# A change to a kernel

A Trainium2 kernel in raw Bass. Each change is traced through the code before it is run; then its result is given, and at the end why.

## The kernel

This version passes the check below. Parts that the changes do not touch are left out, as marked.

~~~python
import math
from contextlib import ExitStack
import concourse.bass as bass
from concourse import mybir
F32 = mybir.dt.float32
F16 = mybir.dt.float16
BF16 = mybir.dt.bfloat16
I32 = mybir.dt.int32
ALU = mybir.AluOpType
ACT = mybir.ActivationFunctionType
AX_X = mybir.AxisListType.X
ds = bass.ds
P = 128
BANK = 512
EXPONENT_BITS = 0x7F800000
EXP_UP = 15
LOG_UP = EXP_UP * math.log(2.0)
HALF_TOP = 14
def attention_pair_kernel(nc, x, wf, bf, wg, bg, wh, bh, gamma0, wq, bq, wk, bk, wv, bv, gamma1, out):
    B, H, W, C = x.shape
    N = H * W
    CK = wf.shape[1]
    T = N // P
    C1 = C + 1
    NQ = N // BANK
    CH = 2 * BANK
    NCH = N // CH
    BPC = CH // P
    KS = 9 * CK
    KM = KS + 3
    MROW = 64
    GFW = 2 * CK
    PW = GFW + C
    VW = C + 1
    TR = BANK // P
    RND = T // TR
    RT = T // BPC
    ATN = N // BANK
    ATS = T * ATN
    U0 = 8
    U1 = 2 * NCH
    RING = 4
    LAG0 = 5
    LAG1 = 7
    STEPS0, STEPS1 = NCH * T, T * NCH
    TURN = 8
    HIGH = [{"act": [0, 1, 2, 4, 5, 6], "pool": [3, 7]}, {"act": [0, 1, 4, 5], "pool": [2, 6]}]
    LOW = [{"dve": [0, 2, 4], "pool": [1, 3, 5, 6, 7]}, {"pool": [0, 1, 2, 4, 5, 6]}]
    WHOLE = 3
    DVE_BEHIND = 1
    FREE_ST, FREE_A, FREE_E0, FREE_S1, FREE_E1 = 2, 2, U0, 2, U1
    FREE_LOW = RING
    FREE = 1
    EARLY = U0 // 4
    MROW_AFTER = 2
    TILES = BPC * ATN
    LINED_UP = T // U0 - 1
# ... lines 58 to 61 left out
    with ExitStack() as ctx:
        def sb(name, shape, dt):
            return ctx.enter_context(nc.sbuf_tensor(name, shape, dt))
        def sem(name):
            return ctx.enter_context(nc.semaphore(name))
        score_banks = ctx.enter_context(nc.psum_tensor("score_banks", [P, 4, BANK], F32))
        sum_banks = ctx.enter_context(nc.psum_tensor("sum_banks", [P, 4, BANK], F32))
# ... lines 69 to 115 left out
        v_scaled = sb("v_scaled", [P, 2, NCH, C], F32)
# ... lines 117 to 130 left out
        chunk_w = sb("chunk_w", [P, 2, NCH], F32)
# ... lines 132 to 134 left out
        inv_sum1 = sb("inv_sum1", [P, 2], F32)
        norm_w = sb("norm_w", [P, 2, NCH], F32)
# ... lines 137 to 139 left out
        xt_ps, xt_act, xt_dve = ([sem(f"{n}_{layer}") for layer in range(2)] for n in ("xt_ps", "xt_act", "xt_dve"))
        pj_ps, pj_act, pj_dve = sem("pj_ps"), sem("pj_act"), sem("pj_dve")
# ... lines 142 to 149 left out
        qk_ps, high_done, low_done = sem("qk_ps"), sem("high_done"), sem("low_done")
# ... lines 151 to 154 left out
        high_by = {"act": sem("high_by_act"), "pool": sem("high_by_pool")}
        low_by = {"dve": sem("low_by_dve"), "pool": sem("low_by_pool")}
        v_abs_ready, v_top_ready = ([sem(f"{n}_{layer}") for layer in range(2)] for n in ("v_abs_ready", "v_top_ready"))
        h_scale_ready = sem("h_scale_ready")
        h_scaled_ready, h_high_ready, h_low_ready = sem("h_scaled_ready"), sem("h_high_ready"), sem("h_low_ready")
        v_split_ready = sem("v_split_ready")
        pool_go = sem("pool_go")
        block = ctx.enter_context(nc.Block())
        N_W = 14
        def wait_x_tr(eng, image, layer):
            eng.wait_ge(xt_act[layer], (image + 1) * RT)
            eng.wait_ge(xt_dve[layer], (image + 1) * RT)
        def loads(image, early=False):
            return image + 1 if early else image * 2
        g_cols = g_tr[:, :, :].rearrange("k a n -> k (a n)")
        g_blocks = g_stack[:, :, :, :].rearrange("p a t c -> p (a t) c")
        def place(chunk):
            return chunk % (2 * NCH)
        def half_of_blocks(r, odd):
            return x_tr[0:C, r * CH:(r + 1) * CH].rearrange("c (k a n) -> c k a n", a=2, n=P)[:, :, odd, :]
        def part_done(table, sems, layer, image, t, u):
# ... lines 176 to 180 left out
            return sems[by], image * ((n[0] * STEPS0 + n[1] * STEPS1) // TURN) + before + t * n[layer] + rank
        def wait_high(eng, layer, image, t, u):
            eng.wait_ge(*part_done(HIGH, high_by, layer, image, t, u))
        def wait_low(eng, layer, image, t, u):
            done, count = part_done(LOW, low_by, layer, image, t, u)
            eng.wait_ge(done, count + FREE_LOW)
        def split_high(copy, slot, u):
            return copy(e_high[:, slot, :], probs[:, u % RING, :])
        def split_low(subtract, slot, u):
            return subtract(e_low[:, slot, :], probs[:, u % RING, :], e_high[:, slot, :], ALU.subtract)
        @block.sync
        def _(sp):
            def load(image, first_block):
                sp.dma_start(x_in[:, first_block:first_block + T, :], x_t[image]).then_inc(x_loaded, 16)
            for col, w_, b_ in ((0, wg, bg), (CK, wf, bf), (GFW, wh, bh)):
                n = w_.shape[1]
                sp.dma_start(w0[0:C, col:col + n], w_).then_inc(w_in, 16)
                sp.dma_start(w0[C:C1, col:col + n], b_.unsqueeze(0)).then_inc(w_in, 16)
            load(0, 0)
            for k, w_, b_ in ((0, wq, bq), (1, wk, bk)):
                sp.dma_start(w1[0:C, k, :], w_).then_inc(w_in, 16)
                sp.dma_start(w1[C:C1, k, :], b_.unsqueeze(0)).then_inc(w_in, 16)
            sp.dma_start(w1v[0:C, :], wv).then_inc(w_in, 16)
            sp.dma_start(w1v[C:C1, :], bv.unsqueeze(0)).then_inc(w_in, 16)
            sp.dma_start(gammas[:, 0:1], gamma0.partition_broadcast(P)).then_inc(w_in, 16)
            sp.dma_start(gammas[:, 1:2], gamma1.partition_broadcast(P)).then_inc(w_in, 16)
            sp.wait_ge(xt_ps[0], RT)
            load(1 % B, 0)
            sp.wait_ge(xt_ps[0], 2 * RT)
            load(0, BPC)
            with sp.Fori(0, B) as image:
                ahead, following = (image + 2) % B, (image + 1) % B
                sp.wait_ge(x_mid_ready, image * NCH + NCH - 1 + FREE)
                load(ahead, 0)
                sp.wait_ge(xt_ps[1], (image + 1) * RT)
                load(following, BPC)
                for j in range(NCH):
                    cols = slice(j * CH, (j + 1) * CH)
                    for part, done in ((k_high, high_done), (k_low, low_done)):
                        sp.wait_ge(done, 2 * (image * NQ + (j + 1) * (CH // BANK)))
                        sp.dma_start(part[0:C, cols], part[C:P, cols]).then_inc(k_copied[j], 16)
                for j in range(NCH):
                    sp.wait_ge(y_ready, image * NCH + j + 1 + FREE)
                    sp.dma_start(out_t[image, :, j * BPC:(j + 1) * BPC, :],
                                 x_mid[:, j * BPC:(j + 1) * BPC, :]).then_inc(y_stored, 16)
            sp.wait_ge(x_loaded, (3 + 2 * B) * 16)
            sp.wait_ge(y_stored, 16 * (NCH * B + FREE))
        @block.gpsimd
        def _(pool):
            nc.gpsimd.memset(ident[:], 0.0).then_inc(ident_zero, 1)
            pool.wait_ge(ident_zero, 1)
            nc.gpsimd.affine_select(out=ident[:], in_=ident[:], compare_op=ALU.not_equal, fill=1.0, base=0,
                                    pattern=[[-1, P]], channel_multiplier=1).then_inc(ident_f, 1)
            pool.wait_ge(ident_f, 1)
            nc.gpsimd.tensor_copy(ident_b[:], ident[:]).then_inc(ident_ready, 1)
            nc.gpsimd.memset(g_stack[:], 0.0).then_inc(const_ready, 1)
# ... lines 237 to 254 left out
            def largest_value(image, layer):
                pool.wait_ge(v_abs_ready[layer], image + 1)
                pool.sem_inc(pool_go, 1)
                nc.gpsimd.partition_all_reduce(v_top[:, layer:layer + 1], v_abs[:, layer:layer + 1], P,
                                               bass.bass_isa.ReduceOp.max).then_inc(v_top_ready[layer], 1)
            def split(layer, image, t, u):
# ... lines 261 to 263 left out
                if high:
                    pool.wait_ge(*((exp0_done, step + 1 + FREE_ST) if layer == 0 else (exp1_done, step + 1 + FREE_S1)))
                    pool.wait_ge(pv0_done if layer == 0 else pv1_done, step + 1)
                    pool.sem_inc(pool_go, 1)
                    split_high(lambda o, i: nc.gpsimd.tensor_scalar(o, i, 1.0, 0.0, ALU.mult, ALU.add), u, u
                               ).then_inc(high_by["pool"], 1)
                if low:
                    wait_high(pool, layer, image, t, u)
                    split_low(nc.gpsimd.tensor_tensor, u, u).then_inc(low_by["pool"], 1)
            def steps1(image, t):
                for u in range(U1):
                    split(1, image, t, u)
            def stack_g(image, par):
                for k in range(3):
                    pool.wait_ge(piece_ready, image * 3 + k + 1)
                    dst = g_stack[:, par, :, 3 * CK * k:3 * CK * (k + 1)].rearrange("p t (r c) -> p t r c", r=3)
                    src = piece[k][:, :, 0:CK].unsqueeze(2).to_broadcast([P, T, 3, CK])
                    one = ones_b[:, :].unsqueeze(2).unsqueeze(3).to_broadcast([P, T, 3, CK])
                    nc.gpsimd.tensor_tensor(dst, src, one, ALU.mult).then_inc(g_stacked, 1)
            def low_values(image, par, r):
                blocks = slice(r * BPC, (r + 1) * BPC)
                pool.wait_ge(h_high_ready, image * NCH + r + 1)
                nc.gpsimd.tensor_tensor(h_low[:, par, blocks, :], proj[:, blocks, GFW:PW],
                                        h_high[:, par, blocks, 0:C], ALU.subtract).then_inc(h_low_ready, 1)
# ... lines 288 to 292 left out
            with pool.Fori(0, B) as image:
                def steps0(q, t):
                    for u in range(U0):
                        split(0, image, q * (T // U0) + t, u)
                def residual(q):
                    pool.wait_ge(x_loaded, 16 * (2 * image + 3))
                    pool.wait_ge(y_stored, (image * NCH + FREE) * 16)
                    pool.wait_ge(att0_ready, image * NCH + q + 1 + FREE)
                    nc.gpsimd.tensor_tensor(x_mid[:, ds(q * BPC, BPC), :], att0[:, :, :],
                                            x_in[:, ds(q * BPC + BPC, BPC), :], ALU.add).then_inc(x_mid_ready, 1)
# ... lines 303 to 316 left out
                    low_values(image + 2, par, r)
                with pool.Fori(0, T // 2) as t:
                    steps1(image, t)
        @block.tensor
        def _(pe):
            def transposes(image, layer, src):
                for r in range(RT):
                    if layer == 1:
                        pe.wait_ge(x_mid_ready, image * NCH + r + 1 + FREE)
                    for k in range(BPC // 2):
                        t = r * BPC + 2 * k
                        mm = nc.tensor.transpose(score_banks[:, r, k * P:(k + 1) * P],
                                                 src[:, t:t + 2, :].rearrange("p a c -> p (a c)"), ident[:, :])
                    mm.then_inc(xt_ps[layer], 1)
            def project0(image, early):
                pe.wait_ge(x_loaded, 16 * loads(image, early))
                transposes(image, 0, x_in)
                wait_x_tr(pe, image, 0)
                pe.wait_ge(h_low_ready, image * NCH + FREE)
                for r in range(RND):
                    if r >= 4:
                        pe.wait_ge(pj_act if r % 2 == 0 else pj_dve, image * (RND // 2) + (r - 4) // 2 + 1)
                    for k in range(TR):
                        t = r * TR + k
                        mm = nc.tensor.matmul(score_banks[:, r % 4, k * P:k * P + PW], x_tr[:, t * P:(t + 1) * P],
                                              w0[:, :], start=True, stop=True)
                    mm.then_inc(pj_ps, 1)
                pe.wait_ge(pj_act, (image + 1) * (RND // 2))
                pe.wait_ge(pj_dve, (image + 1) * (RND // 2))
            def transpose_stacks(image, par, rounds=range(NCH)):
                for r in rounds:
                    for src, stacked, used, ready, which in ((f_stack, f_stacked, ft_sb, ft_ps, 0),
                                                             (g_stack, g_stacked, gt_sb, gt_ps, 1)):
                        if r == 0:
                            pe.wait_ge(stacked, (image + 1) * 3)
                        if r >= 2:
                            pe.wait_ge(used, image * NCH + r - 1)
                        bank = sum_banks[0:KM, 2 * (r % 2) + which, :].bitcast(BF16)
                        rows = KM if which == 0 else KS
                        for k in range(BPC):
                            t = r * BPC + k
                            blk = src[:, t, 0:rows] if which == 0 else src[:, par, t, 0:rows]
                            mm = nc.tensor.transpose(bank[0:rows, k * P:(k + 1) * P], blk, ident_b[:, :])
                        mm.then_inc(ready, 1)
            def max_pass_tiles(ahead, blk, js):
                image, par, q = ahead
                for j in js:
                    pe.wait_ge(a_used, image * ATS + q * TILES + blk * ATN + j + 1)
                    nc.tensor.matmul(sum_banks[:, 2 + j % 2, :], g_tr[0:KS, par, ds(q * CH + blk * P, P)],
                                     f_tr[0:KS, par, j * BANK:(j + 1) * BANK], start=True, stop=True).then_inc(a_ready, 1)
            def max_rows(ahead, tiles_ahead):
                image, par, q = ahead
# ... lines 369 to 374 left out
            def scores0(image, par, q, i, u):
                step = image * NCH * T + q * T + i
                pe.wait_ge(exp0_done, step + 1)
                for h in range(2):
                    mm = nc.tensor.matmul(score_banks[:, 2 * (u % 2) + h, :], f_tr[0:KM, par, ds(i * P, P)],
# ... lines 380 to 389 left out
            def open_sums(banks):
                for j in range(banks):
                    nc.tensor.matmul(sum_banks[:, j, :], zeros[:, :],
                                     zeros[:, :].unsqueeze(1).to_broadcast([P, BANK // P, P]), start=True, stop=True,
                                     skip_group_check=True)
            def values0(image, par, q, t, u):
                t, u = t + u // U0, u % U0
                i = t * U0 + u
                wait_low(pe, 0, image, q * (T // U0) + t, u)
                products(u, lambda n: (n // 4, (n % 4) * VW), VW, VW,
                         h_high[:, par, i, :], h_low[:, par, i, :]).then_inc(pv0_done, 1)
            def pair(u):
                return range(2 * (u % 4), 2 * (u % 4) + 2)
            def first_steps0(image, par, q, behind, ahead):
                with pe.Fori(0, 1) as t:
                    first_turn0(image, par, q, behind, ahead, t)
            def first_turn0(image, par, q, behind, ahead, t):
                if behind is None:
                    pe.wait_ge(exp1_done, image * STEPS1 + FREE_S1)
# ... lines 409 to 423 left out
            def other_steps0(image, par, q, ahead, ahead2):
                def steps(t, last):
                    for u in range(U0):
                        late = last and u == MROW_AFTER + 1
                        tiles = (ahead2, u // 4, pair(u)) if last else (ahead, EARLY + t * EARLY + u // 4, pair(u))
                        scores0(image, par, q, t * U0 + u, u)
                        if not late:
                            max_pass_tiles(*tiles)
                        values0(image, par, q, t, u - LAG0)
                        if last and u == MROW_AFTER:
                            max_rows(ahead, 2 * (MROW_AFTER + 1))
                        if late:
                            pe.wait_ge(mrow_sb, image * NCH + q + 2)
                            max_pass_tiles(*tiles)
                with pe.Fori(1, LINED_UP) as t:
                    steps(t, False)
                with pe.Fori(LINED_UP, LINED_UP + 1) as t:
                    steps(t, True)
            def scores1(image, i, k, u):
                pe.wait_ge(exp1_done, image * STEPS1 + k + 1)
                for h in range(2):
                    col = (u % NCH) * CH + h * BANK
                    bank = score_banks[:, 2 * (u % 2) + h, :]
                    nc.tensor.matmul(bank, q_split[:, ds(i * P, P)], k_high[:, col:col + BANK], start=True, stop=False)
                    mm = nc.tensor.matmul(bank, q_split[:, ds(i * P, P)], k_low[:, col:col + BANK],
                                          start=False, stop=True)
                mm.then_inc(s_ready, 1)
# ... lines 451 to 462 left out
                    return
                wait_low(pe, 1, image, t, u)
                products(u, lambda n: (j, n * C), C, C, v_high[:, u // NCH, j, :],
                         v_low[:, u // NCH, j, :]).then_inc(pv1_done, 1)
            pe.wait_ge(ident_ready, 1)
            pe.wait_ge(const_ready, 10)
            pe.wait_ge(w_in, 16 * N_W)
            with pe.Fori(0, 2) as image:
                project0(image, True)
                transpose_stacks(image, image % 2)
                pe.wait_ge(ft_sb, (image + 1) * NCH)
                pe.wait_ge(gt_sb, (image + 1) * NCH)
            for chunk, blocks in ((0, BPC), (1, EARLY)):
                with pe.Fori(0, blocks) as blk:
                    max_pass_tiles((0, 0, chunk), blk, range(ATN))
            max_rows((0, 0, 0), EARLY * ATN)
            with pe.Fori(0, B) as image:
                par, next_par = image % 2, (image + 1) % 2
                first_steps0(image, par, 0, None, (image, par, 1))
                with pe.Fori(0, NCH - 2) as q:
                    other_steps0(image, par, q, (image, par, q + 1), (image, par, q + 2))
                    first_steps0(image, par, q + 1, q, (image, par, q + 2))
                other_steps0(image, par, NCH - 2, (image, par, NCH - 1), (image + 1, next_par, 0))
                first_steps0(image, par, NCH - 1, NCH - 2, (image + 1, next_par, 0))
                other_steps0(image, par, NCH - 1, (image + 1, next_par, 0), (image + 1, next_par, 1))
                for u in range(U0 - LAG0, U0):
                    values0(image, par, NCH - 1, LINED_UP, u)
                pe.wait_ge(exp0_done, (image + 1) * NCH * T + FREE_ST)
                project0(image + 2, False)
                transposes(image, 1, x_mid)
                wait_x_tr(pe, image, 1)
                for r in range(NCH):
                    for k in range(BPC):
                        t = r * BPC + k
                        mm = nc.tensor.matmul(score_banks[:, r, k * C:(k + 1) * C], x_tr[:, t * P:(t + 1) * P],
                                              w1v[:, :], start=True, stop=True)
                    mm.then_inc(v1_ps, 1)
                    if r == NCH - 2:
                        pe.wait_ge(bound_sent, image + 1)
                        nc.tensor.matmul(sum_banks[:, 0, 0:1], bound_in[:, :].to_broadcast([C1, P]), ones[:, :],
                                         start=True, stop=True).then_inc(bound_ps, 1)
                pe.wait_ge(w1s_ready, image + 1)
                pe.wait_ge(mrow_sb, (image + 1) * NCH + 1)
                pe.wait_ge(att0_ready, (image + 1) * NCH + FREE)
                pe.wait_ge(a_used, ((image + 1) * NCH + 1) * TILES + EARLY * ATN + FREE_A)
                for c in range(NQ):
                    if c < 4:
                        pe.wait_ge(v1_sb, image * NCH + c + 1)
                    else:
                        pe.wait_ge(low_done, 2 * (image * NQ + c - 3))
                    nc.tensor.matmul(score_banks[:, c % 4, :], w1s[:, :], x_tr[:, c * BANK:(c + 1) * BANK],
                                     start=True, stop=True).then_inc(qk_ps, 1)
                pe.wait_ge(low_done, 2 * (image + 1) * NQ)
                def steps1(t, first):
                    for u in range(U1):
                        if first and u < NCH:
                            pe.wait_ge(k_copied[u], 32 * (image + 1))
                        scores1(image, t * 2 + u // NCH, t * U1 + u, u)
                        if first and 0 < u <= NCH:
                            transpose_stacks(image + 2, par, [u - 1])
                        if first and u == LAG1:
                            pe.wait_ge(ft_sb, (image + 3) * NCH)
                            pe.wait_ge(gt_sb, (image + 3) * NCH)
                            open_sums(NCH)
                        if not first or u >= LAG1:
                            values1(image, t, u - LAG1)
# ... lines 529 to 534 left out
        def _(act):
            def transposed(image, layer):
                for r in range(RT):
                    act.wait_ge(xt_ps[layer], image * RT + r + 1)
                    nc.scalar.copy(half_of_blocks(r, 0), score_banks[0:C, r, :].rearrange("c (k n) -> c k n", n=P)
                                   ).then_inc(xt_act[layer], 1)
            def max_rows(chunk):
                act.wait_ge(mrow_ps, chunk + 1)
                nc.scalar.copy(g_cols[MROW:KM, ds(place(chunk) * CH, CH)].rearrange("p (a n) -> p a n", a=2),
                               sum_banks[MROW:KM, 2:4, :]).then_inc(mrow_sb, 1)
            def chunk0(image, q):
                def steps(t, last):
                    for u in range(U0):
                        step = image * NCH * T + q * T + t * U0 + u
                        act.wait_ge(st_ready, step + 1)
                        wait_low(act, 0, image, q * (T // U0) + t, u - RING)
                        nc.scalar.activation(probs[:, u % RING, :].rearrange("p (a n) -> p a n", a=2),
                                             score_banks[:, 2 * (u % 2):2 * (u % 2) + 2, :],
                                             ACT.Exp, bias=log_up[:, 0:1]).then_inc(exp0_done, 1)
                        if u in HIGH[0]["act"]:
                            act.wait_ge(exp0_done, step + 1 + FREE_ST)
                            act.wait_ge(pv0_done, step + 1)
                            split_high(nc.scalar.copy, u, u).then_inc(high_by["act"], 1)
                        if last and u == MROW_AFTER:
                            max_rows(image * NCH + q + 1)
                with act.Fori(0, LINED_UP) as t:
                    steps(t, False)
                steps(LINED_UP, True)
            def project0(image):
                transposed(image, 0)
                for r in range(0, RND, 2):
                    act.wait_ge(pj_ps, image * RND + r + 1)
                    nc.scalar.copy(proj[:, r * TR:(r + 1) * TR, 0:PW],
                                   score_banks[:, r % 4, :].rearrange("p (k n) -> p k n", k=TR)[:, :, 0:PW]
                                   ).then_inc(pj_act, 1)
            def stack_f(image):
                for k in range(3):
                    act.wait_ge(piece_ready, image * 3 + k + 1)
                    dst = f_stack[:, :, 0:KS].rearrange("p t (r k c) -> p t r k c", r=3, k=3)[:, :, :, k, :]
                    src = piece[k][:, :, CK:GFW].unsqueeze(2).to_broadcast([P, T, 3, CK])
                    nc.scalar.copy(dst, src).then_inc(f_stacked, 1)
            def transposed_f(image, par, rounds=range(NCH)):
                for r in rounds:
                    act.wait_ge(ft_ps, image * NCH + r + 1)
                    nc.scalar.copy(f_tr[0:KM, par, r * CH:(r + 1) * CH],
                                   sum_banks[0:KM, 2 * (r % 2), :].bitcast(BF16)).then_inc(ft_sb, 1)
            def scale_values(image, r):
                blocks = slice(r * BPC, (r + 1) * BPC)
                act.wait_ge(h_scale_ready, image + 1)
                nc.scalar.activation(proj[:, blocks, GFW:PW], proj[:, blocks, GFW:PW], ACT.Copy,
                                     scale=v_up[:, 0:1]).then_inc(h_scaled_ready, 1)
            def high_values(image, par, r):
                blocks = slice(r * BPC, (r + 1) * BPC)
                act.wait_ge(h_scaled_ready, image * NCH + r + 1)
                nc.scalar.copy(h_high[:, par, blocks, 0:C], proj[:, blocks, GFW:PW]).then_inc(h_high_ready, 1)
# ... lines 590 to 596 left out
                for r in range(NCH):
                    high_values(image, image % 2, r)
            max_rows(0)
            with act.Fori(0, B) as image:
                par = image % 2
                with act.Fori(0, NCH) as q:
                    chunk0(image, q)
                project0(image + 2)
                transposed(image, 1)
                stack_f(image + 2)
                for r in range(NCH):
                    act.wait_ge(v1_ps, image * NCH + r + 1)
                    nc.scalar.copy(v1[:, r * BPC:(r + 1) * BPC, :],
                                   score_banks[:, r, :].rearrange("p (k c) -> p k c", k=BPC)).then_inc(v1_sb, 1)
                for c in range(NQ):
                    act.wait_ge(qk_ps, image * NQ + c + 1)
                    for dst, rows in ((q_split, slice(0, C)), (k_high, slice(C, P))):
                        nc.scalar.copy(dst[rows, c * BANK:(c + 1) * BANK], score_banks[rows, c % 4, :]
                                       ).then_inc(high_done, 1)
                    if c % 2 == 0:
                        scale_values(image + 2, c // 2)
                    else:
                        high_values(image + 2, par, c // 2)
                def steps1(t, first):
                    for u in range(U1):
                        step = image * STEPS1 + t * U1 + u
                        act.wait_ge(bias_ready, step + 1)
                        if u % 4 == WHOLE:
                            act.wait_ge(pv1_done, step + 1)
                            dst = e_whole[:, u // 4, :]
                        else:
                            wait_low(act, 1, image, t, u - RING)
                            dst = probs[:, u % RING, :]
                        nc.scalar.activation(dst.rearrange("p (a n) -> p a n", a=2),
                                             score_banks[:, 2 * (u % 2):2 * (u % 2) + 2, :],
                                             ACT.Exp, bias=exp_bias[:, u:u + 1], scale=down[:, 0:1],
                                             accum_out=part_sum[:, u // NCH, u % NCH:u % NCH + 1]
                                             ).then_inc(exp1_done, 1)
                        if u in HIGH[1]["act"]:
                            act.wait_ge(exp1_done, step + 1 + FREE_S1)
                            act.wait_ge(pv1_done, step + 1)
                            split_high(nc.scalar.copy, u, u).then_inc(high_by["act"], 1)
                        if u % NCH == NCH - 1:
                            par = u // NCH
                            act.wait_ge(below_ready, image * T + t * 2 + par + 1)
                            nc.scalar.activation(chunk_w[:, par, :], below_max[:, par, :], ACT.Exp
                                                 ).then_inc(chunk_w_ready, 1)
                        if first and 0 < u <= NCH:
                            transposed_f(image + 2, image % 2, [u - 1])
                steps1(0, True)
                with act.Fori(1, T // 2) as t:
                    steps1(t, False)
        @block.vector
        def _(dve):
            class Chain:
                base, n = 0, 0
                def link(self, ins):
                    ins.then_inc(dve_step, 1)
                    self.n += 1
                    dve.wait_ge(dve_step, self.base + self.n)
            chain = Chain()
            nc.vector.memset(x_tr[C:C1, :], 1.0).then_inc(const_ready, 1)
            nc.vector.memset(x_abs[C:C1, :], 1.0).then_inc(const_ready, 1)
            dve.wait_ge(w_in, 16 * N_W)
            chain.link(nc.vector.tensor_reduce(w_row[:, :], w1[:, :, :], mybir.AxisListType.XY, ALU.add,
                                               apply_absolute_value=True))
            START = chain.n
            LINK_PIECES, LINK_MAX, LINK_ATT = 6, 4, 2
            LINK_BOUND, LINK_CHUNK, LINK_BELOW, LINK_W = 13, 1, 1, 5
            LINK_BLOCK = NCH * LINK_CHUNK + LINK_BELOW + LINK_W
            L0 = NCH * (LINK_MAX + LINK_ATT)
            BETWEEN = LINK_PIECES + LINK_BOUND
            PER_IMAGE = L0 + BETWEEN + T * LINK_BLOCK
            def transposed(image, layer):
                for r in range(RT):
                    dve.wait_ge(xt_ps[layer], image * RT + r + 1)
                    nc.vector.tensor_copy(half_of_blocks(r, 1), score_banks[C:P, r, :]
                                          .rearrange("c (k n) -> c k n", n=P)).then_inc(xt_dve[layer], 1)
            def block_max(chunk, blk, js):
                for j in js:
                    dve.wait_ge(a_ready, chunk * TILES + blk * ATN + j + 1)
                    nc.vector.reduce_max(tile_max[:, blk, j:j + 1], sum_banks[:, 2 + j % 2, :], AX_X
                                         ).then_inc(a_used, 1)
            def steps0(image, q, t, chunk, first_block, behind=None):
                for u in range(U0):
                    block_max(chunk, first_block + u // 4, range(2 * (u % 4), 2 * (u % 4) + 2))
                    if behind is not None and u == LAG0:
                        attention0(image, image % 2, behind)
                    for half in range(2):
                        if u - DVE_BEHIND - half in LOW[0]["dve"]:
                            low0(image, q * (T // U0) + t, u - DVE_BEHIND - half, half)
            def other_steps0(image, q):
                ahead = image * NCH + q + 1
                with dve.Fori(1, LINED_UP) as t:
                    steps0(image, q, t, ahead, EARLY + t * EARLY)
                split_max(ahead)
                steps0(image, q, LINED_UP, ahead + 1, 0)
            def low0(image, t, u, half):
                if half == 0:
                    wait_high(dve, 0, image, t, u)
                part = slice(half * BANK, (half + 1) * BANK)
                ins = nc.vector.tensor_tensor(e_low[:, u, part], probs[:, u % RING, part], e_high[:, u, part], ALU.subtract)
                if half == 1:
                    ins.then_inc(low_by["dve"], 1)
            def image_scale(image, layer, extra, gam_down):
                col = slice(layer, layer + 1)
                dve.wait_ge(v_top_ready[layer], image + 1)
                chain.link(nc.vector.tensor_scalar(v_top1[:, col], v_top[:, col], 2.0 ** -100, None, ALU.max))
                chain.link(nc.vector.tensor_scalar(v_pow2[:, col].bitcast(I32), v_top1[:, col].bitcast(I32),
                                                   EXPONENT_BITS, None, ALU.bitwise_and))
# ... lines 707 to 712 left out
                else:
                    chain.link(up_)
            def split_max(chunk):
                dve.wait_ge(a_used, (chunk + 1) * TILES + FREE_A)
                blocks = ds(place(chunk) * BPC, BPC)
                chain.link(nc.vector.reduce_max(row_max0[:, :], tile_max[:, :, :], AX_X))
# ... lines 719 to 724 left out
            def attention0(image, par, q):
                dve.wait_ge(pv0_done, image * NCH * T + (q + 1) * T + FREE_E0)
                dve.wait_ge(x_mid_ready, image * NCH + q + FREE)
                sums = sum_banks[:, 0:2, 0:4 * VW].rearrange("p a (k c) -> p a k c", c=VW)
                chain.link(nc.vector.reciprocal(inv_sum0[:, :, :], sums[:, :, :, C]))
                chain.link(nc.vector.tensor_scalar(inv_gam0[:, :, :], inv_sum0[:, :, :], gam_down0[:, ds(par, 1)], None, ALU.mult))
                nc.vector.tensor_tensor(att0[:, :, :].rearrange("p (a k) c -> p a k c", a=2), sums[:, :, :, 0:C],
                                        inv_gam0[:, :, :].unsqueeze(3).to_broadcast([P, 2, BPC // 2, C]),
                                        ALU.mult).then_inc(att0_ready, 1)
            def rebase(value):
                chain.base, chain.n = value, 0
            def project0(image):
                transposed(image, 0)
                for r in range(1, RND, 2):
                    dve.wait_ge(pj_ps, image * RND + r + 1)
                    nc.vector.tensor_copy(proj[:, r * TR:(r + 1) * TR, 0:PW],
                                          score_banks[:, r % 4, :].rearrange("p (k n) -> p k n", k=TR)[:, :, 0:PW]
                                          ).then_inc(pj_dve, 1)
            def pieces(image):
                dve.wait_ge(pj_dve, (image + 1) * (RND // 2))
                dve.wait_ge(pj_act, (image + 1) * (RND // 2))
                src = proj[:, :, 0:GFW]
                for k in range(3):
                    nc.vector.tensor_copy(piece[k][:, :, :], src).then_inc(piece_ready, 1)
                    if k < 2:
                        dve.wait_ge(piece_ready, image * 3 + k + 1)
                        chain.link(nc.vector.tensor_tensor(src, src, piece[k][:, :, :], ALU.subtract))
            def largest_h():
                nc.vector.tensor_reduce(v_abs[:, 0:1], proj[:, :, GFW:PW], mybir.AxisListType.XY, ALU.max,
                                        apply_absolute_value=True).then_inc(v_abs_ready[0], 1)
            def transposed_g(image, par, rounds=range(NCH)):
                for r in rounds:
                    dve.wait_ge(gt_ps, image * NCH + r + 1)
                    nc.vector.tensor_copy(g_tr[0:KS, par, r * CH:(r + 1) * CH],
                                          sum_banks[0:KS, 2 * (r % 2) + 1, :].bitcast(BF16)).then_inc(gt_sb, 1)
# ... lines 760 to 769 left out
            with dve.Fori(0, BPC) as blk:
                block_max(0, blk, range(ATN))
            split_max(0)
            with dve.Fori(0, EARLY) as blk:
                block_max(1, blk, range(ATN))
            START += 2 * LINK_PIECES + LINK_MAX
            with dve.Fori(0, B) as image:
                start = image * PER_IMAGE + START
                par = image % 2
                steps0(image, 0, 0, image * NCH + 1, EARLY)
                with dve.Fori(0, NCH - 1) as q:
                    rebase(start + q * (LINK_MAX + LINK_ATT))
                    other_steps0(image, q)
                    steps0(image, q + 1, 0, image * NCH + q + 2, EARLY, q)
                    assert chain.n == LINK_MAX + LINK_ATT
                rebase(start + L0 - LINK_MAX - LINK_ATT)
                other_steps0(image, NCH - 1)
                attention0(image, par, NCH - 1)
                rebase(start + L0)
                project0(image + 2)
                pieces(image + 2)
                transposed(image, 1)
                wait_x_tr(dve, image, 1)
                chain.link(nc.vector.tensor_reduce(x_abs[0:C, :], x_tr[0:C, :], AX_X, ALU.max, apply_absolute_value=True))
                nc.vector.tensor_tensor(bound_in[:, :], x_abs[:, :], w_row[:, :], ALU.mult).then_inc(bound_sent, 1)
                dve.wait_ge(bound_ps, image + 1)
                chain.link(nc.vector.tensor_scalar(bound[:, :], sum_banks[:, 0, 0:1], 2.0 ** -100, None, ALU.max))
                chain.link(nc.vector.tensor_scalar(pow2[:, :].bitcast(I32), bound[:, :].bitcast(I32), EXPONENT_BITS,
                                                   None, ALU.bitwise_and))
                chain.link(nc.vector.reciprocal(inv_pow2[:, :], pow2[:, :]))
                chain.link(nc.vector.tensor_scalar(up[:, :], inv_pow2[:, :], 2.0 ** HALF_TOP, None, ALU.mult))
                chain.link(nc.vector.tensor_scalar(down1[:, :], pow2[:, :], 2.0 ** -HALF_TOP, None, ALU.mult))
                chain.link(nc.vector.tensor_tensor(down[:, :], down1[:, :], down1[:, :], ALU.mult))
                chain.link(nc.vector.tensor_scalar(neg_down[:, :], down[:, :], -1.0, None, ALU.mult))
                nc.vector.tensor_scalar(w1s[:, :], w1[:, :, :].rearrange("p a c -> p (a c)"), up[0:C1, 0:1], None,
# ... lines 805 to 807 left out
                nc.vector.tensor_reduce(v_abs[:, 1:2], v1[:, :, :], mybir.AxisListType.XY, ALU.max,
                                        apply_absolute_value=True).then_inc(v_abs_ready[1], 1)
                image_scale(image + 2, 0, 0, gam_down0[:, ds(par, 1)])
                for c in range(NQ):
                    dve.wait_ge(high_done, 2 * (image * NQ + c + 1))
                    cols = slice(c * BANK, (c + 1) * BANK)
                    nc.vector.tensor_tensor(q_split[C:P, cols], score_banks[0:C, c % 4, :], q_split[0:C, cols],
                                            ALU.subtract).then_inc(low_done, 1)
                    nc.vector.tensor_tensor(k_low[C:P, cols], score_banks[C:P, c % 4, :], k_high[C:P, cols],
                                            ALU.subtract).then_inc(low_done, 1)
                image_scale(image, 1, -EXP_UP, gam_down1[:, :])
                assert chain.n == BETWEEN
                def weigh_chunks(i, par):
                    dve.wait_ge(chunk_w_ready, image * T + i + 1)
                    dve.wait_ge(exp1_done, image * STEPS1 + (i + 1) * NCH + FREE_S1)
                    chain.link(nc.vector.tensor_tensor_reduce(
                        out=part_scr[:, :], in0=part_sum[:, par, :], in1=chunk_w[:, par, :], scale=1.0, scalar=0.0,
                        op0=ALU.mult, op1=ALU.add, accum_out=row_sum1[:, par:par + 1]))
                    chain.link(nc.vector.reciprocal(inv_sum1[:, par:par + 1], row_sum1[:, par:par + 1]))
                    chain.link(nc.vector.tensor_scalar(norm_w[:, par, :], chunk_w[:, par, :], inv_sum1[:, par:par + 1],
                                                       v_up[:, 1:2], ALU.mult, ALU.mult))
                def weigh_values(i, par):
                    dve.wait_ge(pv1_done, image * NCH * T + i * NCH + FREE_E1 - NCH)
                    chain.link(nc.vector.tensor_tensor(v_scaled[:, par, :, :],
                                                       v1[:, i, :].unsqueeze(1).to_broadcast([P, NCH, C]),
                                                       norm_w[:, par, :].unsqueeze(2).to_broadcast([P, NCH, C]), ALU.mult))
                def split_values(par):
                    chain.link(nc.vector.tensor_copy(v_high[:, par, :, :], v_scaled[:, par, :, :]))
                    nc.vector.tensor_tensor(v_low[:, par, :, :], v_scaled[:, par, :, :], v_high[:, par, :, :],
                                            ALU.subtract).then_inc(v_split_ready, 1)
                def steps1(t, first):
                    for u in range(U1):
                        k = image * NCH * T + t * U1 + u
                        par, j = u // NCH, u % NCH
                        dve.wait_ge(s_ready, k + 1)
                        chain.link(nc.vector.reduce_max(chunk_max[:, par, j:j + 1],
                                                        score_banks[:, 2 * (u % 2):2 * (u % 2) + 2, :]
                                                        .rearrange("p a n -> p (a n)"), AX_X))
                        nc.vector.tensor_scalar(exp_bias[:, u:u + 1], chunk_max[:, par, j:j + 1], neg_down[:, 0:1],
                                                LOG_UP, ALU.mult, ALU.add).then_inc(bias_ready, 1)
                        if j == NCH - 1:
                            chain.link(nc.vector.reduce_max(row_max1[:, par:par + 1], chunk_max[:, par, :], AX_X))
                            nc.vector.tensor_scalar(below_max[:, par, :], chunk_max[:, par, :],
                                                    row_max1[:, par:par + 1], down[:, 0:1], ALU.subtract, ALU.mult
                                                    ).then_inc(below_ready, 1)
                        if first and 0 < u <= NCH:
                            transposed_g(image + 2, image % 2, [u - 1])
                        if not (first and par == 0):
                            if j == 0:
                                weigh_chunks(t * 2 + par - 1, 1 - par)
                            elif j == 1:
                                weigh_values(t * 2 + par - 1, 1 - par)
                            elif j == 2:
                                split_values(1 - par)
                main = start + L0 + BETWEEN
                rebase(main)
                steps1(0, True)
                with dve.Fori(1, T // 2) as t:
                    rebase(main + t * (2 * LINK_BLOCK) - LINK_W)
                    steps1(t, False)
                    assert chain.n == 2 * LINK_BLOCK
                rebase(start + PER_IMAGE - LINK_W)
                weigh_chunks(T - 1, 1)
                weigh_values(T - 1, 1)
                split_values(1)
                dve.wait_ge(pv1_done, (image + 1) * NCH * T + FREE_E1)
                for j in range(NCH):
                    blocks = slice(j * BPC, (j + 1) * BPC)
                    nc.vector.scalar_tensor_tensor(
                        out=x_mid[:, blocks, :].rearrange("p k c -> p (k c)"), in0=sum_banks[:, j, :],
                        scalar=gam_down1[:, :], in1=x_mid[:, blocks, :].rearrange("p k c -> p (k c)"),
                        op0=ALU.mult, op1=ALU.add).then_inc(y_ready, 1)
_INS = ['x', 'L0_conv_wf', 'L0_conv_bf', 'L0_conv_wg', 'L0_conv_bg', 'L0_conv_wh', 'L0_conv_bh', 'L0_conv_gamma',
        'L1_conv_Wq', 'L1_conv_bq', 'L1_conv_Wk', 'L1_conv_bk', 'L1_conv_Wv', 'L1_conv_bv', 'L1_conv_gamma']
def kernel(**inputs):
# ... lines 883 to 888 left out
    for name in _INS:
        a = _np.ascontiguousarray(inputs[name])
        arrays[f"in_{name}_dram"] = a
        args.append(nc.dram_tensor(f"in_{name}_dram", a.shape, _mybir.dt.from_np(a.dtype), kind="ExternalInput").ap())
    shape = tuple(inputs['x'].shape)
    args.append(nc.dram_tensor("out_0_dram", shape, _mybir.dt.float32, kind="ExternalOutput").ap())
# ... lines 895 to 898 left out
~~~

## The check

Each version is built for the chip and then run in the instruction-level simulator with its race detector on. The run must end, and the outputs must be finite and agree with the reference within bounds. A version can fail by a data race, a semaphore race, a deadlock, NaN or inf, wrong values, a read of memory that it has not written, or a refusal by the build. The simulator fills memory that was never written with NaN and refuses most reads of bytes that still belong to an earlier tile.

## Change 1, to the kernel above

~~~diff
--- before.py
+++ after.py
@@ -44,7 +44,7 @@
     LAG1 = 7
     STEPS0, STEPS1 = NCH * T, T * NCH
     TURN = 8
-    HIGH = [{"act": [0, 1, 2, 4, 5, 6], "pool": [3, 7]}, {"act": [0, 1, 4, 5], "pool": [2, 6]}]
+    HIGH = [{"act": [0, 1, 2, 4, 5, 6], "pool": [3, 7]}, {"act": [0, 2, 4, 6], "pool": [1, 5]}]
     LOW = [{"dve": [0, 2, 4], "pool": [1, 3, 5, 6, 7]}, {"pool": [0, 1, 2, 4, 5, 6]}]
     WHOLE = 3
     DVE_BEHIND = 1
@@ -161,9 +161,9 @@
         pool_go = sem("pool_go")
         block = ctx.enter_context(nc.Block())
         N_W = 14
-        def wait_x_tr(eng, image, layer):
-            eng.wait_ge(xt_act[layer], (image + 1) * RT)
-            eng.wait_ge(xt_dve[layer], (image + 1) * RT)
+        def wait_x_tr(eng, image, layer, r=RT - 1):
+            eng.wait_ge(xt_act[layer], image * RT + r + 1)
+            eng.wait_ge(xt_dve[layer], image * RT + r + 1)
         def loads(image, early=False):
             return image + 1 if early else image * 2
         g_cols = g_tr[:, :, :].rearrange("k a n -> k (a n)")
@@ -323,6 +323,7 @@
                 for r in range(RT):
                     if layer == 1:
                         pe.wait_ge(x_mid_ready, image * NCH + r + 1 + FREE)
+                        pe.wait_ge(pj_act if r % 2 == 0 else pj_dve, (image + 2) * (RND // 2) + (RND - 4 + r) // 2 + 1)
                     for k in range(BPC // 2):
                         t = r * BPC + 2 * k
                         mm = nc.tensor.transpose(score_banks[:, r, k * P:(k + 1) * P],
@@ -331,9 +332,10 @@
             def project0(image, early):
                 pe.wait_ge(x_loaded, 16 * loads(image, early))
                 transposes(image, 0, x_in)
-                wait_x_tr(pe, image, 0)
                 pe.wait_ge(h_low_ready, image * NCH + FREE)
                 for r in range(RND):
+                    if r * TR % BPC == 0:
+                        wait_x_tr(pe, image, 0, r * TR // BPC)
                     if r >= 4:
                         pe.wait_ge(pj_act if r % 2 == 0 else pj_dve, image * (RND // 2) + (r - 4) // 2 + 1)
                     for k in range(TR):
@@ -341,8 +343,6 @@
                         mm = nc.tensor.matmul(score_banks[:, r % 4, k * P:k * P + PW], x_tr[:, t * P:(t + 1) * P],
                                               w0[:, :], start=True, stop=True)
                     mm.then_inc(pj_ps, 1)
-                pe.wait_ge(pj_act, (image + 1) * (RND // 2))
-                pe.wait_ge(pj_dve, (image + 1) * (RND // 2))
             def transpose_stacks(image, par, rounds=range(NCH)):
                 for r in rounds:
                     for src, stacked, used, ready, which in ((f_stack, f_stacked, ft_sb, ft_ps, 0),
@@ -469,6 +469,8 @@
             pe.wait_ge(w_in, 16 * N_W)
             with pe.Fori(0, 2) as image:
                 project0(image, True)
+                pe.wait_ge(pj_act, (image + 1) * (RND // 2))
+                pe.wait_ge(pj_dve, (image + 1) * (RND // 2))
                 transpose_stacks(image, image % 2)
                 pe.wait_ge(ft_sb, (image + 1) * NCH)
                 pe.wait_ge(gt_sb, (image + 1) * NCH)
@@ -490,8 +492,8 @@
                 pe.wait_ge(exp0_done, (image + 1) * NCH * T + FREE_ST)
                 project0(image + 2, False)
                 transposes(image, 1, x_mid)
-                wait_x_tr(pe, image, 1)
                 for r in range(NCH):
+                    wait_x_tr(pe, image, 1, r)
                     for k in range(BPC):
                         t = r * BPC + k
                         mm = nc.tensor.matmul(score_banks[:, r, k * C:(k + 1) * C], x_tr[:, t * P:(t + 1) * P],
@@ -512,9 +514,10 @@
                         pe.wait_ge(low_done, 2 * (image * NQ + c - 3))
                     nc.tensor.matmul(score_banks[:, c % 4, :], w1s[:, :], x_tr[:, c * BANK:(c + 1) * BANK],
                                      start=True, stop=True).then_inc(qk_ps, 1)
-                pe.wait_ge(low_done, 2 * (image + 1) * NQ)
                 def steps1(t, first):
                     for u in range(U1):
+                        if first and u < 2:
+                            pe.wait_ge(low_done, 2 * ((image + 1) * NQ - 2 + 2 * u))
                         if first and u < NCH:
                             pe.wait_ge(k_copied[u], 32 * (image + 1))
                         scores1(image, t * 2 + u // NCH, t * U1 + u, u)
@@ -603,11 +606,12 @@
                     chunk0(image, q)
                 project0(image + 2)
                 transposed(image, 1)
-                stack_f(image + 2)
                 for r in range(NCH):
                     act.wait_ge(v1_ps, image * NCH + r + 1)
                     nc.scalar.copy(v1[:, r * BPC:(r + 1) * BPC, :],
                                    score_banks[:, r, :].rearrange("p (k c) -> p k c", k=BPC)).then_inc(v1_sb, 1)
+                    if r == NCH - 2:
+                        stack_f(image + 2)
                 for c in range(NQ):
                     act.wait_ge(qk_ps, image * NQ + c + 1)
                     for dst, rows in ((q_split, slice(0, C)), (k_high, slice(C, P))):
@@ -650,9 +654,13 @@
         def _(dve):
             class Chain:
                 base, n = 0, 0
-                def link(self, ins):
+                def count(self, ins):
                     ins.then_inc(dve_step, 1)
                     self.n += 1
+                def link(self, ins):
+                    self.count(ins)
+                    self.wait()
+                def wait(self):
                     dve.wait_ge(dve_step, self.base + self.n)
             chain = Chain()
             nc.vector.memset(x_tr[C:C1, :], 1.0).then_inc(const_ready, 1)
@@ -677,14 +685,21 @@
                     dve.wait_ge(a_ready, chunk * TILES + blk * ATN + j + 1)
                     nc.vector.reduce_max(tile_max[:, blk, j:j + 1], sum_banks[:, 2 + j % 2, :], AX_X
                                          ).then_inc(a_used, 1)
-            def steps0(image, q, t, chunk, first_block, behind=None):
+            def steps0(image, q, t, chunk, first_block, behind=None, start=False):
                 for u in range(U0):
                     block_max(chunk, first_block + u // 4, range(2 * (u % 4), 2 * (u % 4) + 2))
                     if behind is not None and u == LAG0:
                         attention0(image, image % 2, behind)
                     for half in range(2):
-                        if u - DVE_BEHIND - half in LOW[0]["dve"]:
-                            low0(image, q * (T // U0) + t, u - DVE_BEHIND - half, half)
+                        step = u - DVE_BEHIND - half
+                        if step % U0 in LOW[0]["dve"] and not (start and step < 0):
+                            low0(image, q * (T // U0) + t, step, half)
+            def last_lows0(image):
+                for u in range(U0, U0 + DVE_BEHIND + 1):
+                    for half in range(2):
+                        step = u - DVE_BEHIND - half
+                        if step < U0 and step in LOW[0]["dve"]:
+                            low0(image, NCH * (T // U0) - 1, step, half)
             def other_steps0(image, q):
                 ahead = image * NCH + q + 1
                 with dve.Fori(1, LINED_UP) as t:
@@ -694,6 +709,7 @@
             def low0(image, t, u, half):
                 if half == 0:
                     wait_high(dve, 0, image, t, u)
+                u = u % U0
                 part = slice(half * BANK, (half + 1) * BANK)
                 ins = nc.vector.tensor_tensor(e_low[:, u, part], probs[:, u % RING, part], e_high[:, u, part], ALU.subtract)
                 if half == 1:
@@ -776,7 +792,7 @@
             with dve.Fori(0, B) as image:
                 start = image * PER_IMAGE + START
                 par = image % 2
-                steps0(image, 0, 0, image * NCH + 1, EARLY)
+                steps0(image, 0, 0, image * NCH + 1, EARLY, start=True)
                 with dve.Fori(0, NCH - 1) as q:
                     rebase(start + q * (LINK_MAX + LINK_ATT))
                     other_steps0(image, q)
@@ -784,14 +800,15 @@
                     assert chain.n == LINK_MAX + LINK_ATT
                 rebase(start + L0 - LINK_MAX - LINK_ATT)
                 other_steps0(image, NCH - 1)
+                last_lows0(image)
                 attention0(image, par, NCH - 1)
                 rebase(start + L0)
                 project0(image + 2)
-                pieces(image + 2)
                 transposed(image, 1)
                 wait_x_tr(dve, image, 1)
                 chain.link(nc.vector.tensor_reduce(x_abs[0:C, :], x_tr[0:C, :], AX_X, ALU.max, apply_absolute_value=True))
                 nc.vector.tensor_tensor(bound_in[:, :], x_abs[:, :], w_row[:, :], ALU.mult).then_inc(bound_sent, 1)
+                pieces(image + 2)
                 dve.wait_ge(bound_ps, image + 1)
                 chain.link(nc.vector.tensor_scalar(bound[:, :], sum_banks[:, 0, 0:1], 2.0 ** -100, None, ALU.max))
                 chain.link(nc.vector.tensor_scalar(pow2[:, :].bitcast(I32), bound[:, :].bitcast(I32), EXPONENT_BITS,
@@ -824,11 +841,11 @@
                         out=part_scr[:, :], in0=part_sum[:, par, :], in1=chunk_w[:, par, :], scale=1.0, scalar=0.0,
                         op0=ALU.mult, op1=ALU.add, accum_out=row_sum1[:, par:par + 1]))
                     chain.link(nc.vector.reciprocal(inv_sum1[:, par:par + 1], row_sum1[:, par:par + 1]))
-                    chain.link(nc.vector.tensor_scalar(norm_w[:, par, :], chunk_w[:, par, :], inv_sum1[:, par:par + 1],
+                    chain.count(nc.vector.tensor_scalar(norm_w[:, par, :], chunk_w[:, par, :], inv_sum1[:, par:par + 1],
                                                        v_up[:, 1:2], ALU.mult, ALU.mult))
                 def weigh_values(i, par):
                     dve.wait_ge(pv1_done, image * NCH * T + i * NCH + FREE_E1 - NCH)
-                    chain.link(nc.vector.tensor_tensor(v_scaled[:, par, :, :],
+                    chain.count(nc.vector.tensor_tensor(v_scaled[:, par, :, :],
                                                        v1[:, i, :].unsqueeze(1).to_broadcast([P, NCH, C]),
                                                        norm_w[:, par, :].unsqueeze(2).to_broadcast([P, NCH, C]), ALU.mult))
                 def split_values(par):
@@ -868,7 +885,9 @@
                     assert chain.n == 2 * LINK_BLOCK
                 rebase(start + PER_IMAGE - LINK_W)
                 weigh_chunks(T - 1, 1)
+                chain.wait()
                 weigh_values(T - 1, 1)
+                chain.wait()
                 split_values(1)
                 dve.wait_ge(pv1_done, (image + 1) * NCH * T + FREE_E1)
                 for j in range(NCH):
~~~

### Trace

1. Hunks in order.
 - `HIGH[1]`: act [0,2,4,6], pool [1,5]; touches `e_high`, `probs`, `high_by`.
 - `wait_x_tr` gains `r`, with target `image * RT + r + 1` on `xt_act` and `xt_dve`.
 - `transposes` layer 1 gains a `pj_act`/`pj_dve` wait per bank.
 - `project0` (PE): the whole-image `wait_x_tr` becomes one wait every `BPC` blocks, and the two closing `pj` waits go.
 - The early loop takes those `pj` waits.
 - v1 matmuls: `wait_x_tr(pe, image, 1, r)` per r.
 - `low_done` wait is split over u = 0 and 1.
 - ACT: `stack_f` moves into the v1 loop.
 - DVE `Chain` is split into `count`, `wait` and `link`.
 - DVE `steps0`, `low0` and new `last_lows0`: wrapped step index.
 - `pieces` moves behind `bound_sent`.
 - `norm_w` and `v_scaled` are counted without an immediate wait; two `chain.wait()` calls are added at the tail.

2. Sizes. `score_banks[0:C]` and `score_banks[C:P]` pair up, so C = 64. The literal input shape is not printed. `TR = BANK // P` = 4. Project matmuls use `r % 4`, and transposes use `score_banks[:, r, ...]` with RT ≤ 4. N = 4096 is taken: T = 32, NCH = 4, BPC = 8, RND = 8, RT = 4, NQ = 8, U1 = 8.

3. `HIGH[1]`. Each list keeps its length (4 and 2), so any per-turn totals built on `n` keep their values; the rest of `part_done` is left out. Steps 3 and 7 stay whole. Does ACT at u=6 read a finished `probs[:, 2]`? It waits `exp1_done >= step + 1 + FREE_S1`, its own exponential. Pool at u=1 waits the same count, as far as the printed `if high:` branch shows. Slot `e_high[:, u]` is freed by `pv1_done >= step + 1`, which with 8 initial credits is the product of step-8. Pool's low at u=0 needs ACT's high at 0, issued just after exponential 0, and exponential 4 needs low 0: no cycle.

4. `wait_x_tr` in PE `project0`. Trips: r=0 waits index 0, r=2 index 1, r=4 index 2, r=6 index 3. Is the `x_tr` operand ready? r=0 and r=1 read blocks 0..7, columns 0..1023, which `half_of_blocks(0, 0)` and `half_of_blocks(0, 1)` write before counts reach 1. r=2 and r=3 read blocks 8..15, covered by count 2. The operand reads are ordered.

5. Are the destination banks free as well? `transposes(image, 0, x_in)` fills `score_banks[:, r, k * P:(k + 1) * P]` for r = 0..3, so all four banks hold transposed data awaiting evacuation. ACT reads `score_banks[0:C, r, :]` and increments `xt_act[0]`; DVE reads `score_banks[C:P, r, :]` and increments `xt_dve[0]`. The project matmul writes `score_banks[:, r % 4, k * P:k * P + PW]`. Image 0, by hand:
 - r=0: both counts ≥ 1; writes bank 0; copies of bank 0 are done.
 - r=1: no new wait, since 1 * 4 % 8 = 4. It writes bank 1. The copies of bank 1 are those raising the counts to 2, and nothing so far has asked for 2.
 - r=2: waits for 2; writes bank 2, whose copies raise the counts to 3.
 - r=3: no new wait; writes bank 3, whose copies raise the counts to 4.

6. Could another wait cover bank 1? `pe.wait_ge(h_low_ready, image * NCH + FREE)` concerns `h_low` of an earlier image. `x_loaded` is a DMA count. The `pj_act`/`pj_dve` wait begins at `r >= 4`. PE queue order places matmul r=1 after transpose r=1, but not after ACT's or DVE's read of it. The old full wait for (image + 1) * RT was what ordered them. So PE's write to bank 1 is unordered against ACT's and DVE's reads of the same bank and quadrants. The Trainium skill (PSUM page) says the engines run unsynchronized there, and two engines on one bank and quadrant at once raise a collision instead of being arbitrated. If the matmul wins, `x_tr` columns 1024 and up take projection data. This is a finding, met in the first early trip, and again for image+2.

7. Layer 1 transposes: r=0 waits `pj_act >= (image+2)*4 + 3`, the copy of project round 4, bank 0; r=1 waits `pj_dve` for round 5, bank 1; r=2 and r=3 wait for count 4, rounds 6 and 7. Banks match.

8. v1 matmuls: round r writes bank r after waiting index r, and reads block group r. Here bank and index agree, unlike step 5.

9. `low_done` split: u=0 waits 2*((image+1)*8 - 2), so c ≤ 5 is read out and banks 0 and 1 are free for `scores1`. u=1 waits for all eight, freeing banks 2 and 3. `k_copied[u]` still guards each chunk of `k_high` and `k_low`.

10. Moved `pieces` and `stack_f`. ACT at r=2 has passed `v1_ps` 3, then waits `piece_ready`. DVE posts `bound_sent` before `pieces`, and `pieces` needs only the `pj` counts. PE needs only `bound_sent` for the bound matmul, so round 3 comes. No cycle; the chain's total of links is unchanged.

11. Chain split. `norm_w` is counted at j=0; the `reduce_max` link at j=1 waits for a total that includes it, before `weigh_values` reads it. `v_scaled`, counted at j=1, is covered by the link at j=2. The tail calls `chain.wait()` after each. Every operand is ordered.

12. `steps0` wrap: at u=0 the steps are -1 and -2, modulo 8 giving 7 and 6, and neither is in [0,2,4]. `last_lows0` meets steps 7, 6, 8 and 7: no instruction. These hunks are inert with `DVE_BEHIND` = 1.

13. Weighing. The step 5 fault stands in printed code: project rounds 1, 2 and 3 overwrite banks whose transposes ACT and DVE may still be reading, with no semaphore path. The missing order exists on every schedule, so the race detector should meet it in the first `project0`. Wrong `x_tr` values would come only on some timings and later. The forecast is a data race.

Verdict before the run: it fails with a data race (chance of passing: 4 in 100).

### Result

The version failed with a data race.

~~~text
PsumBankConflict: PSUM bank conflict (core 0): DVE READ(score_banks) and the earlier PE WRITE(score_banks) both use PSUM bank 1, partitions 64-95, and nothing orders them: the earlier instruction is PE instruction #22 and engine DVE is only synchronized with PE instructions through #8.
Prior Instruction I-830 :  PE Matmult out=[dt.float32@score_banks_set+640:[[2048, 128], [1, 80]]] in=[dt.float32@w0_set:[[80, 65], [1, 80]], dt.float32@x_tr_set+640:[[4096, 65], [1, 128]]] start_tensor_calc=True stop_tensor_calc=True tile_size=(128, 128) tile_position=(0, 0) 
Current Instruction I-9596 : DVE TensorCopy wait:S[xt_ps_0]>=R[DVE_tmp_9593] out=[dt.float32@x_tr_set+1152:[[4096, 64], [256, 4], [1, 128]]] in=[dt.float32@score_banks_set+131584:[[2048, 64], [1, 512]]]  update:S[xt_dve_0]++1
~~~

## Trying a fix

Step 5 found this: PE I-830, at score_banks +640 and x_tr +640, is project round 1, k=1, in bank 1; DVE I-9596 is that bank's pending evacuation. Round r below RT must wait for index r, which frees its bank and also covers operand group r * TR // BPC.

~~~diff
--- before.py
+++ after.py
@@ -335,6 +335,6 @@
                 pe.wait_ge(h_low_ready, image * NCH + FREE)
                 for r in range(RND):
-                    if r * TR % BPC == 0:
-                        wait_x_tr(pe, image, 0, r * TR // BPC)
+                    if r < RT:
+                        wait_x_tr(pe, image, 0, r)
                     if r >= 4:
                         pe.wait_ge(pj_act if r % 2 == 0 else pj_dve, image * (RND // 2) + (r - 4) // 2 + 1)
~~~

Rounds 0 to 3 now wait for both copies of the very bank they overwrite, and rounds 4 to 7 keep their pj waits while their operands are covered by index 3. All four transposes are issued before these waits, so no cycle arises. The remaining risk is a second fault hidden by this first one, in the moved pieces, the split low_done wait or the counted chain links; the printed lines order all of them. Chance of passing: 88 in 100.

The patched version passed the check.

The pass confirms that the waits at rounds 0 to 3 are enough for this check, and the patched version was not run on a chip. The patch cures the fault, adds no order beyond what each bank needs, and keeps every other hunk, though none was tested alone. The forecast's "All four transposes" is false: there are sixteen, four per bank.

## Why change 1 failed

The rule is in the code: a bank may be rewritten only after both copies have counted it. The passing kernel's full `wait_x_tr(pe, image, 0)` ensured that. A chip could go wrong in the same way, if the accesses overlap: the Trainium skill (PSUM page) says overlapping engines on one bank and quadrant raise a collision, and an early matmul destroys data not yet copied.

The trace in hindsight. Steps 5 and 6 decided it, for they tested the destination bank and not only the operand. ACT's matching race follows from the same code, though no run names it. The patched version also closes the gap at rounds 2 and 3.

Step 10 is false where it says `pieces` "needs only the `pj` counts": it also waits on `piece_ready` and, through `chain.link`, on `dve_step`, both raised by DVE itself. Its finding of no cycle stands.

The message's row step of 4096 for `x_tr` settles step 2's N = 4096. The patched version leaves the other hunks in place, so the simulator met no fault in them. Step 3 rested partly on the left-out parts of `part_done` and `split`.

To carry over. When one wait for all transposed blocks is split into waits per block, check each matmul's destination bank as well as its operand columns: some wait before the matmul must cover the copies that still have to read that bank.
